# A change to a kernel

A Trainium2 kernel in Tile. Each change is traced through the code before it is run; then its result is given, and at the end why.

## The inputs

From the reference program:

~~~python
kernel_name = 'mk_conv_preact_d2_conv_nhwc64_2f6f09'
~~~

The reference program's inputs, by name, type and shape:

~~~text
x: float32 [1, 512, 512, 64]
L0_conv_sequence_mask: int32 [1, 512]
L0_conv_norm_w: float32 [64]
L0_conv_norm_b: float32 [64]
L0_conv_left_w: float32 [64, 64]
L0_conv_left_b: float32 [64]
L0_conv_right_w: float32 [64, 64]
L0_conv_right_b: float32 [64]
L0_conv_lgate_w: float32 [64, 64]
L0_conv_lgate_b: float32 [64]
L0_conv_rgate_w: float32 [64, 64]
L0_conv_rgate_b: float32 [64]
L0_conv_ogate_w: float32 [64, 64]
L0_conv_ogate_b: float32 [64]
L0_conv_onorm_w: float32 [64]
L0_conv_onorm_b: float32 [64]
L0_conv_out_w: float32 [64, 64]
L0_conv_out_b: float32 [64]
L1_conv_w_real: float32 [64, 64, 12, 12]
L1_conv_w_imag: float32 [64, 64, 12, 12]
~~~

## The kernel

This version passes the check below. Parts that the changes do not touch are left out, as marked.

~~~python
from contextlib import ExitStack
import numpy as np
import concourse.bass as bass
import concourse.tile as tile
from concourse import mybir
from concourse._compat import with_exitstack
F32 = mybir.dt.float32
I32 = mybir.dt.int32
AF = mybir.ActivationFunctionType
ALU = mybir.AluOpType
AX = mybir.AxisListType
PSUM = bass.MemoryType.PSUM
DRAM = bass.MemoryType.DRAM
P = 128
N = 512
C = 64
S = 4
HALF = N // 2
RB = 8
NB = N // RB
U = RB // 2
G = 32
MODES = 12
M2 = 2 * MODES
EPS = 1e-5
JC = 32
NJ = N // JC
K = 2 * P
# ... lines 29 to 32 left out
def conv_preact_kernel(ctx: ExitStack, tc: tile.TileContext, t: dict):
    nc = tc.nc
    x, out = t["x"], t["out"]
    const = ctx.enter_context(tc.tile_pool(name="const", bufs=1))
    dram = ctx.enter_context(tc.tile_pool(name="dram", bufs=1, space=DRAM))
# ... lines 38 to 41 left out
    mask_i32 = const.tile([P, 4], I32, name="mask_i32")
    nc.sync.dma_start(mask_i32, t["sequence_mask"].rearrange("o (b p) -> p (o b)", p=P))
    def load_const(name, shape):
        c = const.tile(shape, F32, name=name)
        nc.scalar.dma_start(c, t[name])
        return c
    rank_p = const.tile([P, 4], F32, name="rank_p")
    slot_t = const.tile([P, 4, 2 + M2], F32, name="slot_t")
    slot_row = const.tile([1, N], I32, name="slot_row")
# ... lines 51 to 56 stand in the diff
        def load_here(queue, name, shape):
            c = xp.tile(shape, F32, name=name)
            queue.dma_start(c, t[name])
            return c
        table = load_here(nc.scalar, "c_table", [P, 4, 2 + M2])
# ... lines 62 to 65 left out
        center = load_const("c_center", [P, P])
# ... lines 67 to 70 left out
        nc.sync.dma_start(few_i, t["c_iota"][:, : NJ // 2])
# ... lines 72 to 75 left out
        nc.tensor.matmul(cum_ps[:, 0:4], tri, valid, start=True, stop=True)
        nc.tensor.matmul(cum_ps[:, 4:8], ones, valid, start=True, stop=True)
        cum = xp.tile([P, 8], F32, name="cum")
        nc.vector.tensor_copy(cum, cum_ps)
        for b in range(1, 4):
# ... lines 81 to 86 stand in the diff
        nc.vector.scalar_tensor_tensor(d, cum[:, 0:4], -1.0, rest, ALU.add, ALU.subtract)
        nc.vector.tensor_mul(d, d, valid)
        nc.vector.tensor_add(rank_p, d, rest)
        hot = xp.tile([P, 4, N], F32, name="hot")
        def mark(sb):
            for b in range(4):
                one = slice(sb * P, (sb + 1) * P)
                nc.vector.tensor_scalar(hot[:, b, one], iota[:, one], rank_p[:, b : b + 1], None, ALU.is_equal)
        mark(0)
        for sb in range(4):
# ... lines 97 to 105 left out
            nc.vector.tensor_scalar(base, slot_t[:, sb, 0:1], float(NJ), None, ALU.mult)
            nc.vector.tensor_scalar(src_i[:, sb, :], iota[:, :NJ], base, None, ALU.add)
# ... lines 108 to 112 left out
        nc.vector.tensor_scalar(slot_row, row_ps, float(K), None, ALU.min)
    weights, biases = {}, {}
    def load_weights(pool, queue):
# ... lines 116 to 121 left out
        loaded = []
# ... lines 123 to 127 left out
        ):
            raw = pool.tile([P, P], F32, name="raw_" + name)
# ... lines 130 to 138 left out
        def make(keep, slots=None):
            with tc.tile_pool(name="wps", bufs=2, space=PSUM) as wps:
                for name, nw, nb, raw, b, k in loaded:
# ... lines 142 to 147 left out
                    weights[name] = home.tile([P, P], F32, name="w_" + name)
# ... lines 149 to 193 left out
    def group_norm_affine(keep, sets, each, name, with_mean=lambda: None, with_variance=lambda ab: None):
# ... lines 195 to 197 left out
        with tc.tile_pool(name="gn_" + name, bufs=1) as gp, tc.tile_pool(
            name="gnp_" + name, bufs=1, space=PSUM
        ) as gps:
# ... lines 201 to 224 left out
            rs = rsqrt(gp, var_ps, 1.0 / n, EPS, [P, groups])
# ... lines 226 to 232 left out
    def spectral(ab2, mode):
        with tc.tile_pool(name="sw", bufs=1) as sw, tc.tile_pool(name="sps", bufs=1, space=PSUM) as sps, tc.tile_pool(
            name="spq", bufs=2, space=PSUM
        ) as spq:
# ... lines 237 to 273 left out
            of = sw.tile([P, MODES, P], F32, name="of")
# ... lines 275 to 283 left out
            for hb in range(4):
                hs = slice(hb * P, (hb + 1) * P)
# ... lines 286 to 296 left out
    def general(gc):
        lr_d = dram.tile([2, 2, C, N, HALF], F32, name="lr_d")
        gate_d = dram.tile([2, C, N, HALF], F32, name="gate_d")
        tri_d = dram.tile([2, C, N, HALF], F32, name="tri_d")
# ... lines 301 to 304 left out
        with tc.tile_pool(name="wprep", bufs=1) as wp:
# ... lines 306 to 311 left out
        with tc.tile_pool(name="mprep", bufs=1) as mp:
# ... lines 313 to 317 left out
            mk = mp.tile([P, 4], I32, name="mk")
# ... lines 319 to 331 left out
        with tc.tile_pool(name="st1", bufs=1) as sp:
            stats = sp.tile([P, G, NCH, 6], F32, name="stats1")
            with tc.tile_pool(name="st1x", bufs=3) as xp:
# ... lines 335 to 350 left out
        def layer_norm_sums(ps_pool, sq_pool, var, u, src):
            cps = ps_pool.tile([P, N], F32, name="center_ps", tag="a")
            nc.tensor.matmul(cps, center, src, start=True, stop=True)
            sq = sq_pool.tile([P, N], F32, name="sq")
# ... lines 355 to 357 left out
        def layer_norm_rstd(pool, var):
# ... lines 359 to 362 left out
            rs = pool.tile([P, U * 4 * 2], F32, name="ln_rs")
# ... lines 364 to 374 left out
        with tc.tile_pool(name="bx", bufs=3) as xp, tc.tile_pool(name="bg", bufs=3) as gp, tc.tile_pool(
            name="bw", bufs=3
        ) as wk, tc.tile_pool(name="bo", bufs=2) as op, tc.tile_pool(name="bpa", bufs=3, space=PSUM) as pa, tc.tile_pool(
            name="bpv", bufs=1, space=PSUM
        ) as pv, tc.tile_pool(name="bpp", bufs=4, space=PSUM) as pp:
# ... lines 380 to 412 left out
                    nc.tensor.matmul(ops, weights["ogate"], xn, start=True, stop=True)
# ... lines 414 to 425 left out
        with tc.tile_pool(name="cin", bufs=3) as ip, tc.tile_pool(name="cout", bufs=3) as op, tc.tile_pool(
            name="cps", bufs=6, space=PSUM
        ) as pp:
# ... lines 429 to 453 left out
        with tc.tile_pool(name="st2", bufs=1) as sp:
            stats = sp.tile([P, G, NB, 6], F32, name="stats2")
            with tc.tile_pool(name="dx", bufs=3) as xp, tc.tile_pool(name="dt", bufs=3) as tp, tc.tile_pool(
# ... lines 457 to 506 left out
        with tc.tile_pool(name="ex", bufs=4) as xp, tc.tile_pool(name="ei", bufs=4) as ip, tc.tile_pool(
            name="eps", bufs=6, space=PSUM
        ) as pp:
            for q in range(NB):
                xt = xp.tile([P, RB, S, C], F32, name="ex_t")
                flat = xt.rearrange("p h s c -> p h (s c)")
# ... lines 513 to 520 left out
    def compact(fc):
        left_d = dram.tile([C, K, K], F32, name="left_d")
        right_d = dram.tile([C, K, K], F32, name="right_d")
        u_d = dram.tile([P, K + 1, 2, C], F32, name="u_d")
        modes_d = dram.tile([N, M2, C], F32, name="modes_d")
        tri_d = dram.tile([C, K, K], F32, name="tri_d")
        tiles = x.rearrange("o h (k j) c -> (o h k) (j c)", k=NJ)
# ... lines 528 to 534 left out
        def gather(dst, src, idx, r, jc):
            nc.gpsimd.indirect_dma_start(
                out=dst, out_offset=None, in_=src, in_offset=bass.IndirectOffsetOnAxis(ap=idx[:, r, jc : jc + 1], axis=0)
            )
        def slots_of(engine, jc, first=0, last=JC):
            regs = []
            for k in range(first, last, 16):
                _, some = nc.values_load_multi_w_load_instructions(
                    slot_row[0:1, jc * JC + k : jc * JC + min(k + 16, last)], engines=(engine,), min_val=0, max_val=K,
                    skip_runtime_bounds_check_because="a rank is not negative, and the minimum with K was taken",
                )
                regs += some
            return regs
        with tc.tile_pool(name="xc", bufs=1) as cp:
            xc = cp.tile([P, K + 1, 2, C], F32, name="xc")
            with tc.tile_pool(name="f1", bufs=1) as sp, tc.tile_pool(name="f1x", bufs=2) as xp, tc.tile_pool(
                name="f1y", bufs=4
            ) as yp, tc.tile_pool(name="f1p", bufs=6, space=PSUM) as pt, tc.manual_schedule():
# ... lines 553 to 566 left out
                for jc in range(NJ):
                    if jc % quarter == 0:
                        stats = sp.tile([P, 1, 16 * quarter, 6], F32, name="stats1c")
                    for r in range(4):
                        flat = xgs[jc][1][r].rearrange("p j c -> p (j c)")
# ... lines 572 to 590 left out
            with tc.tile_pool(name="fn", bufs=2) as np_, tc.tile_pool(name="fw", bufs=2) as wk, tc.tile_pool(
                name="fr", bufs=3
            ) as rp, tc.tile_pool(name="fg", bufs=1) as sp, tc.tile_pool(name="fo", bufs=5) as op, tc.tile_pool(
                name="fpt", bufs=2, space=PSUM
            ) as pt, tc.tile_pool(name="fpc", bufs=1, space=PSUM) as pc, tc.tile_pool(
                name="fpp", bufs=1, space=PSUM
            ) as pp, tc.manual_schedule():
                groups = K // 4
                totals, rss, rbs, xns, todo = {}, {}, {}, {}, []
# ... lines 600 to 608 left out
                def centered(q):
                    cps = pc.tile([P, 8, C], F32, name="cc_ps")
                    for i in range(4):
                        nc.tensor.matmul(
                            cps[:, 2 * i : 2 * i + 2, :], gts(q)[:, i * P : (i + 1) * P], center, start=True, stop=True
                        )
                    sq = wk.tile([P, 8, C], F32, name="sqc")
                    nc.scalar.activation(sq, cps, AF.Square)
                    k, n = divmod(q, QB)
                    if n == 0:
                        totals[k] = rp.tile([P, QB * 8], F32, name="total")
                    return sq, totals[k][:, 8 * n : 8 * n + 8]
                def factors(k):
# ... lines 622 to 647 left out
                for q in range(-lead - 1, groups):
# ... lines 649 to 662 left out
                    if live(lead):
                        sq, total = centered(q + lead)
# ... lines 665 to 679 left out
                    if live(0):
                        for side, dst in enumerate((left_d, right_d)):
                            nc.sync.dma_start(
                                dst[:, 4 * q : 4 * q + 4, :].rearrange("c j k -> c (j k)"),
                                res[side * C : (side + 1) * C].rearrange("c j r k -> c (j r k)"),
                            )
        rows_of = {}
        with tc.tile_pool(name="rb", bufs=2) as rp, tc.tile_pool(name="rbp", bufs=2, space=PSUM) as rps:
            for name in ("ogate", "out"):
                wide = rp.tile([P, P], F32, name="wide_" + name, tag="wide")
                nc.vector.tensor_copy(wide, biases[name].to_broadcast([P, P]))
                ps = rps.tile([P, C], F32, name="row_" + name, tag="row")
                nc.tensor.matmul(ps, wide, ident[:, :C], start=True, stop=True)
                rows_of[name] = fc.tile([P, C], F32, name="bias_row_" + name)
                nc.vector.tensor_copy(rows_of[name], ps)
        nc.gpsimd.dma_start(u_d[:, K, 0, :], rows_of["out"])
        nc.gpsimd.dma_start(u_d[:, K, 1, :], rows_of["out"])
        center_x = fc.tile([P, P], F32, name="center_x")
        gate_x = fc.tile([P, P], F32, name="gate_x")
        nc.vector.tensor_scalar(center_x, center, ab1[:, 0:1], None, ALU.mult)
        nc.vector.tensor_scalar(gate_x, weights["ogate"], ab1[:, 0:1], None, ALU.mult)
        with tc.tile_pool(name="tri", bufs=1) as trp:
            places = trp.tile([P, K * 2 * C], F32, name="places")
            dst_i = fc.tile([P, 4, NJ // 2], I32, name="dst_i")
            base = fc.tile([P, 4], F32, name="dst_base")
            nc.vector.tensor_scalar(base, rank_p, float(NJ // 2), None, ALU.mult)
            for b in range(4):
                nc.vector.tensor_scalar(dst_i[:, b, :], few_i, base[:, b : b + 1], None, ALU.add)
            mask_s = fc.tile([P, K], F32, name="mask_s")
            mask_own = fc.tile([P, 2], F32, name="mask_own")
            with tc.tile_pool(name="mk", bufs=1) as mk, tc.tile_pool(name="mkp", bufs=1, space=PSUM) as mps:
                mask_ps = mps.tile([P, K], F32, name="mask_ps")
                for b in range(2):
                    wide = mk.tile([P, P], F32, name=f"wide{b}")
# ... lines 714 to 724 stand in the diff
                name="tpo", bufs=3, space=PSUM
            ) as ps_o, tc.manual_schedule():
                raws, turned_c, sides_c = {}, {}, {}
                def load_sides(c):
                    for name, src in (("left", left_d), ("right", right_d)):
                        raws[name, c] = ip.tile([P, 2, K], F32, name=name + "_raw")
                        nc.sync.dma_start(raws[name, c], src[c].rearrange("(p b) k -> p b k", b=2))
                def turn_sides(c):
                    for name in ("left", "right"):
                        raw = raws.pop((name, c))
                        tps = turned_c[name, c] = ps_t.tile([P, 2, K], F32, name="side_ps")
                        for kb in range(2):
                            for b in range(2):
                                nc.tensor.transpose(
                                    tps[:, kb, b * P : (b + 1) * P], raw[:, b, kb * P : (kb + 1) * P], ident
                                )
                def keep_sides(c):
                    lt = tp.tile([P, 2, K], F32, name="left_t")
                    nc.vector.tensor_copy(lt, turned_c.pop(("left", c)))
                    rt = tp.tile([P, 2, K], F32, name="right_t")
                    tps = turned_c.pop(("right", c))
# ... lines 746 to 751 left out
                def product(c):
                    lt, rt = sides_c.pop(c)
                    ps = ps_o.tile([P, 2, K], F32, name="tri_c_ps")
# ... lines 755 to 757 left out
                                ps[:, b, :], lt[:, kb, b * P : (b + 1) * P], rt[:, kb, :], start=(kb == 0), stop=(kb == 1)
                            )
                    out_t = op.tile([P, 2, K], F32, name="tri_t")
                    for b in range(2):
                        nc.vector.scalar_tensor_tensor(
# ... lines 763 to 768 stand in the diff
                    if c + 2 < C:
                        turn_sides(c + 2)
                    if 0 <= c + 1 < C:
                        keep_sides(c + 1)
                    if c >= 0:
# ... lines 774 to 785 stand in the diff
                nc.scalar.dma_start(col_basis, t["c_table"][:, :, 2:])
                turn = lp.tile([P, P], F32, name="turn")
                nc.scalar.dma_start(turn, t["c_turn"])
                last_basis = lp.tile([P, 8, M2], F32, name="last_basis")
                nc.scalar.dma_start(last_basis, t["c_last_basis"])
                last_mask = lp.tile([P, M2], F32, name="last_mask")
# ... lines 792 to 800 stand in the diff
                def columns(h, pool):
                    q = P if h < 3 else P - JC
                    by = modes_t.rearrange("p (m k) c -> p m (k c)", k=2)
                    ps = pool.tile([P, 4, P], F32, name="t_ps").rearrange("p i k -> p (i k)")[:, : MODES * M2]
                    ps = ps.rearrange("p (m n) -> p m n", m=MODES)
# ... lines 806 to 810 left out
                def fetch(h):
                    q = P if h < 3 else P - JC
                    (nc.scalar if h == 3 else nc.sync).dma_start(modes_t[:q], modes_d[h * P : h * P + q])
                spread_e = places[:, 7 * 64 * C - 8 * 2 * MODES * M2 : 7 * 64 * C]
                spread_e = spread_e.rearrange("p (j k m n) -> p j k m n", j=8, k=2, m=MODES)
                def prepare(some):
                    for i in some:
                        nc.scalar.mul(spread_e[:, :, i // MODES, i % MODES, :], last_basis, last_mask[:, i : i + 1])
                free = 3 * 64 * C + C * MODES * MODES
                buffers = [place(7)[:, JC:], places[:, free : free + JC * C].rearrange("p (n c) -> p n c", c=C)]
                buffers += [place(2)[:, r * JC : (r + 1) * JC] for r in range(2)]
                ranked = [h.rearrange("s (k j) c -> (s k) (j c)", k=NJ // 2) for h in x1_h]
                tiles_left = [(jc, b) for jc in range(NJ) for b in range(4)]
                fetched = {}
                def fetch_rows(i):
                    jc, b = tiles_left[i]
                    fetched[jc, b] = buffers[i % AHEAD]
                    gather(fetched[jc, b].rearrange("p j c -> p (j c)"), ranked[jc // 8], dst_i, b, jc % 8)
# ... lines 829 to 871 stand in the diff
                            nc.tensor.transpose(tps[:, i, :], flat[:, o : o + P], ident)
                        xts[s] = tp.tile([P, 4, P], F32, name="xt_c")
                        nc.scalar.activation(xts[s], tps, AF.Identity, bias=ab1[:, 2:3])
                    def times(pool, name, s, w):
                        ps = pool.tile([P, 8, C], F32, name=name)
# ... lines 877 to 908 stand in the diff
                            totals[k % 2][:, 8 * (n - 1) : 8 * (n + 1)], sqs.pop(s // 2), AX.X, ALU.add
                        )
                    def root(k):
                        rss[k] = small.tile([P, SIZE * 8], F32, name="rs_n")
                        nc.scalar.activation(rss[k], totals[k % 2], AF.Sqrt, bias=eps, scale=1.0 / C)
                    def load(k, r):
                        jc, half = units[k]
# ... lines 916 to 925 stand in the diff
                            u = us[jc][:, 16 * (c % 2) : 16 * (c % 2) + 16, c // 2, :]
                        else:
                            u = rows_of["out"].unsqueeze(1).to_broadcast([P, 16, C])
                        nc.gpsimd.tensor_mul(zs[k, c], zs[k, c], u)
                    def added(k, c):
                        xr = x_of(k)[:, 16 * c : 16 * c + 16, :]
                        nc.gpsimd.tensor_add(xr, xr, zs.pop((k, c)))
                    def finished():
                        z = zs.pop((last, 3))
                        made = [ps_c.tile([P, 8, C], F32, name="c_ps") for _ in range(2)]
                        for i, ps in enumerate(made):
                            u = bias_ps["out"].unsqueeze(1).to_broadcast([P, 8, C])
                            nc.vector.tensor_mul(ps, z[:, 8 * i : 8 * i + 8, :], u)
                        for i, ps in enumerate(made):
                            xr = x_of(last)[:, 48 + 8 * i : 56 + 8 * i, :]
                            nc.vector.tensor_add(xr, xr, ps)
                    def store(k, r):
                        jc, half = units[k]
                        b = 2 * half + r
                        nc.sync.dma_start(
                            x1_h[jc // 8][b * P : (b + 1) * P, (jc % 8) * JC : (jc % 8 + 1) * JC, :].rearrange("p j c -> p (j c)"),
                            x_of(k)[:, r * JC : (r + 1) * JC].rearrange("p j c -> p (j c)"),
                        )
                    def transform(k, r):
                        jc, half = units[k]
                        if k % 2 == 0 and r == 0:
                            fs[jc] = ps_f.tile([P, N], F32, name="f_ps")
                        for g in range(4):
                            o = r * JC + 8 * g
                            nc.tensor.matmul(
                                fs[jc][32 * g : 32 * g + 32, :], hb[:, 2 * half + r, :],
                                x_of(k)[:, o : o + 8, :].rearrange("p j c -> p (j c)"),
                                start=(k % 2 == 0 and r == 0), stop=(k % 2 == 1 and r == 1), tile_position=(0, 32 * g),
                            )
                    def save(jc):
                        ft = places[:, 7 * 64 * C + M2 * C : 7 * 64 * C + 32 * C].rearrange("p (j c) -> p j c", c=C)
                        nc.scalar.copy(ft.rearrange("p j c -> p (j c)"), fs.pop(jc))
                        if jc == NJ - 1:
                            ps = ends[0].rearrange("p m n -> p (m n)")
                            for j in range(8):
                                for k in range(2):
                                    e = spread_e[:, j, k].rearrange("p m n -> p (m n)")
                                    nc.tensor.matmul(
                                        ps[k * C : (k + 1) * C], ft[:, j, :], e,
                                        start=False, stop=(j == 7), tile_position=(0, k * C),
                                    )
                            return
                        for g in range(4):
                            o = jc * JC + 8 * g
                            queue = nc.scalar if jc == NJ - 2 else nc.sync
                            queue.dma_start(modes_d[o : o + 8].rearrange("j m c -> m j c"), ft[32 * g : 32 * g + M2])
                    def statistics(k, groups):
                        if k % 4 == 0 and 0 in groups:
                            st[k // 4] = s1.tile([P, G, 4, 6], F32, name="stats2c", bufs=2)
                        for g in groups:
                            nc.vector.bn_stats(st[k // 4][:, g, k % 4, :], x_of(k)[:, :, 2 * g : 2 * g + 2])
                    def join_means(i):
                        means, m2, n, _ = chunks(sets, st[i])
                        nc.vector.tensor_reduce(sum_ps[0], means, AX.X, ALU.add)
                        nc.vector.tensor_reduce(sum_ps[1], m2, AX.X, ALU.add)
                        less_mean(means, sum_ps[0], n)
                    def join_squares(i):
                        means = chunks(sets, st[i])[0]
                        nc.scalar.activation(means, means, AF.Square)
                        nc.scalar.copy(sets[0][:, :, i], sum_ps[0])
                    def join_rest(i):
                        means, _, _, count = chunks(sets, st[i])
                        between = s1.tile([P, G], F32, name="between")
                        nc.vector.tensor_reduce(between, means, AX.X, ALU.add)
# ... lines 995 to 1111 stand in the diff
                                nc.sync.dma_start(
                                    wide[part * C : (part + 1) * C, o], t[name][:, o].rearrange("c o m n -> c o (m n)")
                                )
                with tc.tile_pool(name="lq", bufs=1) as qp, tc.tile_pool(name="lx0", bufs=1) as xp0, tc.tile_pool(
                    name="lx1", bufs=1
                ) as xp1, tc.tile_pool(name="lx2", bufs=1) as xp2:
                    xps = (xp0, xp1, xp2)
                    picks = qp.tile([P, MODES, 3 * 36], F32, name="picks")
                    for i, xp in enumerate(xps):
                        buffers += [xp.tile([P, JC, C], F32, name=f"lx_t{i}_{j}") for j in range((2, 2, 1)[i])]
                        if i > 0:
                            buffers += [place(i - 1)[:, r * JC : (r + 1) * JC] for r in range(2)]
                    spare = places[:, 7 * 64 * C - 8 * 2 * MODES * M2 : 7 * 64 * C]
                    buffers += [spare[:, i * JC * C : (i + 1) * JC * C].rearrange("p (n c) -> p n c", c=C) for i in range(2)]
# ... lines 1126 to 1135 left out
                    with tc.tile_pool(name="sps", bufs=1, space=PSUM) as sps:
# ... lines 1137 to 1144 left out
                        def join_modes(ab):
                            nc.vector.tensor_add(v[:, 0], sums[:, :, :MODES], turned[:, :, MODES:])
                            nc.vector.tensor_sub(v[:, 1], turned[:, :, :MODES], sums[:, :, MODES:])
                            for k in range(2):
                                h = slice(k * C, (k + 1) * C)
                                one = v[h, k, 0, 0:1]
# ... lines 1151 to 1178 left out
                    def back_columns(jb, pq, pt, first):
                        it = parts[:, jb // 2, : 256 * 16].rearrange("p (j o) -> p j o", o=16)
                        for g2 in range(2):
# ... lines 1182 to 1190 left out
                            for i in range(2):
                                g = 2 * g2 + i
                                src = pair[i].rearrange("p m k o -> p (m k) o")
                                for k, q in enumerate(qs):
                                    dst = q[:, :, 6 * g : 6 * g + 6].rearrange("p o r -> p r o")
# ... lines 1196 to 1200 left out
                        for o4 in range(4):
# ... lines 1202 to 1205 left out
                            dst = it[:, (jb % 2) * P : (jb % 2 + 1) * P, 4 * o4 : 4 * o4 + 4].rearrange("p j o -> p o j")
# ... lines 1207 to 1210 left out
                    with tc.tile_pool(name="lpq0", bufs=4, space=PSUM) as pq, tc.tile_pool(
# ... lines 1212 to 1214 left out
                    with tc.tile_pool(name="lpq", bufs=2, space=PSUM) as pq, tc.tile_pool(
                        name="lpt", bufs=2, space=PSUM
                    ) as pt, tc.tile_pool(name="lps", bufs=4, space=PSUM) as pp:
# ... lines 1218 to 1243 left out
    with tc.If(rows_with_mask < K + 1) as few:
        with tc.tile_pool(name="fconst", bufs=1) as fc:
            compact(fc)
    with few.Else():
        with tc.tile_pool(name="gconst", bufs=1) as gc:
            general(gc)
def _constants():
    half = np.arange(P) // C
# ... lines 1252 to 1311 left out
~~~

## The check

Each version is built for the chip and then run in the instruction-level simulator with its race detector on. The run must end, and the outputs must be finite and agree with the reference within bounds. A version can fail by a data race, a semaphore race, a deadlock, NaN or inf, wrong values, a read of memory that it has not written, or a refusal by the build. The simulator fills memory that was never written with NaN and refuses most reads of bytes that still belong to an earlier tile. Tile gives a tile its slot at its first write; tiles of one tag take their slots in the order in which the code first writes them, while other ready work may be reordered; a deadlock over slots is found when the kernel is built.

## Change 1, to the kernel above

~~~diff
--- before.py
+++ after.py
@@ -51,6 +51,7 @@
     src_i = const.tile([P, 4, NJ], I32, name="src_i")
     few_i = const.tile([P, NJ // 2], F32, name="few_i")
     n_i = const.tile([1, 1], I32, name="n_i")
+    n_f = const.tile([1, 1], F32, name="n_f")
     with tc.tile_pool(name="ix", bufs=1) as xp, tc.tile_pool(
         name="ixp", bufs=1, space=PSUM
     ) as xps, tc.manual_schedule():
@@ -81,6 +82,7 @@
             nc.vector.tensor_add(cum[:, 4 + b : 5 + b], cum[:, 4 + b : 5 + b], cum[:, 3 + b : 4 + b])
         nc.vector.tensor_add(cum[:, 1:4], cum[:, 1:4], cum[:, 4:7])
         nc.vector.tensor_copy(n_i, cum[0:1, 7:8])
+        nc.vector.tensor_copy(n_f, cum[0:1, 7:8])
         rest = xp.tile([P, 4], F32, name="rest")
         nc.vector.scalar_tensor_tensor(rest, table[:, :, 0], cum[:, 7:8], cum[:, 0:4], ALU.add, ALU.subtract)
         d = xp.tile([P, 4], F32, name="rank_d")
@@ -714,11 +716,33 @@
                     nc.vector.tensor_copy(wide, slot_t[:, b, 1:2].to_broadcast([P, P]))
                     nc.tensor.matmul(mask_ps[:, b * P : (b + 1) * P], wide, ident, start=True, stop=True)
                 nc.vector.tensor_copy(mask_s, mask_ps)
+                past = mk.tile([1, N], I32, name="past")
+                nc.vector.tensor_scalar(past, slot_row, n_f, float(K), ALU.is_ge, ALU.mult)
+                nc.vector.tensor_max(slot_row, slot_row, past)
                 own = mk.tile([P, 2, P], F32, name="own")
                 nc.vector.tensor_mul(
                     own, mask_s.rearrange("p (q b) -> p b q", b=2), ident.unsqueeze(1).to_broadcast([P, 2, P])
                 )
                 nc.vector.tensor_reduce(mask_own, own, AX.X, ALU.add)
+            SIZE = 8
+            LEAD = 13
+            EARLY = 15
+            RING = 5
+            PARTS = K * 2 // 64
+            units = [(jc, half) for jc in range(NJ) for half in ((1, 0) if jc < NJ - 1 else (0, 1))]
+            line = [0, "p0", "p1", "p2"]
+            for k in range(1, len(units)):
+                line.append(k)
+                if k % 2 == 1 and k > 1 and 2 + k // 2 < PARTS:
+                    line.append(f"p{2 + k // 2}")
+            parts_at = {int(one[1:]): i for i, one in enumerate(line) if isinstance(one, str)}
+            at = {one: i for i, one in enumerate(line) if not isinstance(one, str)}
+            part_of = {i: q for q, i in parts_at.items()}
+            unit_of = {i: k for k, i in at.items()}
+            total_g = len(line) * SIZE
+            order = (0, 1, 3, 4, 2)
+            def place(i):
+                return places[:, i * 64 * C : (i + 1) * 64 * C].rearrange("p (n c) -> p n c", c=C)
             with tc.tile_pool(name="ti", bufs=5) as ip, tc.tile_pool(name="tt", bufs=3) as tp, tc.tile_pool(
                 name="to", bufs=4
             ) as op, tc.tile_pool(name="tpt", bufs=5, space=PSUM) as ps_t, tc.tile_pool(
@@ -763,6 +787,11 @@
                             out_t[:, b], ps[:, b, :], mask_own[:, b : b + 1], mask_s, ALU.mult, ALU.mult
                         )
                     nc.sync.dma_start(tri_d[c].rearrange("(p b) i -> p b i", b=2), out_t)
+                def load_first(r):
+                    jc, half = units[0]
+                    dst = place(order[0])[:, r * JC : (r + 1) * JC].rearrange("p j c -> p (j c)")
+                    nc.vector.memset(dst[:, :1], 0.0)
+                    gather(dst, tiles, src_i, 2 * half + r, jc)
                 for c in range(4):
                     load_sides(c)
                 for c in range(-2, C):
@@ -774,12 +803,8 @@
                         product(c)
                     if 4 <= c + 6 < C:
                         load_sides(c + 6)
-            SIZE = 8
-            LEAD = 13
-            RING = 5
-            first = K * 2 // 64
-            units = [(jc, half) for jc in range(NJ) for half in ((1, 0) if jc < NJ - 1 else (0, 1))]
-            total_g = (first + len(units)) * SIZE
+                    if c in (C // 2, 3 * C // 4):
+                        load_first(c // (3 * C // 4))
             with tc.manual_schedule(), tc.tile_pool(name="late", bufs=1) as lp:
                 sets = chunk_sets(lp, 8)
                 col_basis = lp.tile([P, 4, M2], F32, name="col_basis")
@@ -792,9 +817,6 @@
                 nc.scalar.dma_start(last_mask, t["c_last_mask"])
                 sums = lp.tile([P, MODES, M2], F32, name="sums")
                 nc.vector.memset(sums, 0.0)
-                order = (0, 1, 3, 4, 2)
-                def place(i):
-                    return places[:, i * 64 * C : (i + 1) * 64 * C].rearrange("p (n c) -> p n c", c=C)
                 wide = places[:, 3 * 64 * C : 3 * 64 * C + C * MODES * MODES].rearrange("p (a b) -> p a b", a=C)
                 parts = wide.rearrange("p a b -> p (a b)").rearrange("p (k f) -> p k f", k=2)
                 modes_t = places[:, 7 * 64 * C : 7 * 64 * C + M2 * C].rearrange("p (m c) -> p m c", c=C)
@@ -829,43 +851,38 @@
                 ends = []
                 transposed = ExitStack()
                 ps_t = transposed.enter_context(tc.tile_pool(name="np_t", bufs=2, space=PSUM))
-                with tc.tile_pool(name="np_x", bufs=LEAD + 2) as tp, tc.tile_pool(name="np_q", bufs=2) as sqp, tc.tile_pool(
+                with tc.tile_pool(name="np_x", bufs=EARLY + 2) as tp, tc.tile_pool(name="np_q", bufs=2) as sqp, tc.tile_pool(
                     name="np_s", bufs=3
                 ) as small, tc.tile_pool(name="oz", bufs=4) as zp, tc.tile_pool(
                     name="o1", bufs=1
-                ) as s1, tc.tile_pool(name="np_n", bufs=1, space=PSUM) as ps_n, tc.tile_pool(name="opf", bufs=1, space=PSUM) as ps_f, ExitStack() as products:
-                    ps_y = products.enter_context(tc.tile_pool(name="np_b", bufs=2, space=PSUM))
-                    ps_c = ps_w = None
-                    both = lp.tile([P, P], F32, name="both")
-                    for h in range(2):
-                        hs = slice(h * C, (h + 1) * C)
-                        nc.vector.tensor_copy(both[hs, :C], center[hs, hs])
-                        nc.vector.tensor_copy(both[hs, C:], weights["out"][hs, hs])
+                ) as s1, tc.tile_pool(name="np_n", bufs=1, space=PSUM) as ps_n, tc.tile_pool(
+                    name="opf", bufs=1, space=PSUM
+                ) as ps_f, tc.tile_pool(name="np_c", bufs=2, space=PSUM) as ps_c, tc.tile_pool(
+                    name="np_w", bufs=2, space=PSUM
+                ) as ps_w:
                     scratch = ps_n.tile([P, 4, P], F32, name="scratch")
                     sum_ps = [scratch[:, 3, i * G : (i + 1) * G] for i in range(2)]
                     bias_ps = {"out": scratch[:, 2, :C], "ogate": scratch[:, 2, C:]}
                     for name, ps in bias_ps.items():
                         nc.vector.tensor_copy(ps, rows_of[name])
                     totals = [scratch[:, i, : SIZE * 8] for i in range(2)]
-                    factors = [scratch[:, i, SIZE * 8 :] for i in range(2)]
                     eps = lp.tile([P, 1], F32, name="eps")
                     nc.vector.memset(eps, EPS)
                     xts, rss, sqs, us, zs, fs, st = {}, {}, {}, {}, {}, {}, {}
                     last = len(units) - 1
-                    products_t = [place(6).rearrange("p n c -> p (n c)")[:, i * 2 * N : (i + 1) * 2 * N] for i in range(4)]
                     def x_of(k):
                         return place(order[k % RING])
-                    def load_product(q):
+                    def load_product(s):
+                        xts[s] = tp.tile([P, 4, P], F32, name="xt_c")
+                        o = (part_of[s // SIZE] * SIZE + s % SIZE) // 2 * 4 * N + s % 2 * N
                         for h in range(2):
                             nc.sync.dma_start(
-                                products_t[q % 4][h * C : (h + 1) * C],
-                                tri_d.rearrange("c j i -> c (j i)")[:, (2 * q + h) * 2 * N : (2 * q + h + 1) * 2 * N],
+                                xts[s][h * C : (h + 1) * C].rearrange("p i k -> p (i k)"),
+                                tri_d.rearrange("c j i -> c (j i)")[:, o + 2 * h * N : o + (2 * h + 1) * N],
                             )
                     def transpose(s):
                         k, n = divmod(s, SIZE)
-                        if k < first:
-                            return
-                        flat = x_of(k - first).rearrange("p n c -> p (n c)")
+                        flat = x_of(unit_of[k]).rearrange("p n c -> p (n c)")
                         tps = ps_t.tile([P, 4, P], F32, name="t_ps")
                         for i in range(4):
                             o = (8 * n + 2 * i) * C
@@ -877,32 +894,14 @@
                         for i in range(4):
                             nc.tensor.matmul(ps[:, 2 * i : 2 * i + 2, :], xts[s][:, i, :], w, start=True, stop=True)
                         return ps
-                    def centered(s):
-                        if s >= first * SIZE:
-                            return times(ps_c, "c_ps", s, center_x)
-                        ps = ps_y.tile([P, 2, 4, P], F32, name="y_ps")
-                        q, e = divmod(s, 2)
-                        of = products_t[q % 4][:, e * N : (e + 1) * N].rearrange("p (i k) -> p i k", i=4)
-                        for i in range(4):
-                            for h in range(2):
-                                hs = slice(h * C, (h + 1) * C)
-                                nc.tensor.matmul(ps[:, h, i, :], of[hs, i, :], both[hs], start=True, stop=True)
-                        xts[s] = tp.tile([P, 4, P], F32, name="xt_c")
-                        return ps
-                    def raw(s):
-                        return xts[s].rearrange("p h (i c) -> p (h i) c", c=C).rearrange("p (h i) c -> p h i c", h=2)
-                    def of_pair(t, e):
-                        return t.rearrange("p (h e i) c -> p h e i c", h=2, e=2)[:, :, e]
+                    def in_pair(t, e):
+                        return t.rearrange("p (h e i) c -> p e i h c", h=2, e=2)[:, e]
                     def squared(s, cps):
                         n = s % SIZE
                         if n % 2 == 0:
                             sqs[s // 2] = sqp.tile([P, 16, C], F32, name="sq_c")
                         sq = sqs[s // 2][:, 8 * (n % 2) : 8 * (n % 2) + 8, :]
-                        if s >= first * SIZE:
-                            nc.scalar.activation(sq, cps, AF.Square)
-                        else:
-                            nc.scalar.activation(of_pair(sqs[s // 2], n % 2), cps[:, :, :, :C], AF.Square)
-                            nc.scalar.copy(raw(s), cps[:, :, :, C:])
+                        nc.scalar.activation(sq, cps, AF.Square)
                     def summed(s):
                         k, n = divmod(s, SIZE)
                         nc.vector.tensor_reduce(
@@ -916,10 +915,16 @@
                         gather(
                             x_of(k)[:, r * JC : (r + 1) * JC].rearrange("p j c -> p (j c)"), tiles, src_i, 2 * half + r, jc
                         )
-                    def load_u(jc):
+                    waiting = []
+                    def plan_u(jc):
+                        def some(k, regs=[]):
+                            if k % 16 == 0:
+                                regs[:] = slots_of(mybir.EngineType.SP, jc, k, k + 16)
+                            for j in range(k, k + 2):
+                                slot = regs[j % 16]
+                                nc.sync.dma_start(us[jc][:, j], u_d[:, bass.ds(slot, 1)].rearrange("p o r c -> p (o r) c"))
                         us[jc] = place(5 + jc % 2).rearrange("p (j r) c -> p j r c", r=2)
-                        for j, slot in enumerate(slots_of(mybir.EngineType.SP, jc)):
-                            nc.sync.dma_start(us[jc][:, j], u_d[:, bass.ds(slot, 1)].rearrange("p o r c -> p (o r) c"))
+                        waiting.extend(lambda k=k: some(k) for k in range(0, JC, 2))
                     def gated(k, c):
                         jc, half = units[k]
                         if half == 0:
@@ -995,117 +1000,117 @@
                         nc.vector.scalar_tensor_tensor(
                             sets[1][:, :, i], sum_ps[1], 1.0 / count, between, ALU.mult, ALU.add
                         )
-                    loaded = 0
+                    loads = {}
+                    for u in range(1, len(units)):
+                        at_k = max(at[u] - 3, at[u - 5] + 2 if u >= 5 else 0)
+                        loads[at_k * SIZE + 3], loads[at_k * SIZE + 6] = (u, 0), (u, 1)
+                    assert len(loads) == 2 * len(units) - 2
+                    plans = {}
+                    for jc in range(NJ):
+                        after = [parts_at[min(jc, PARTS - 1)]] + [at[units.index((jc - 2, 0))] for _ in range(jc >= 2)]
+                        plans.setdefault((max(after) + 1) * SIZE + 4, []).append(jc)
                     for s in range(-LEAD, total_g + 2 * SIZE):
                         k, n = divmod(s, SIZE)
-                        v = k - first
+                        v = unit_of.get(k, last + k - len(line) + 1 if k >= len(line) else None)
+                        by_age = [unit_of.get(k - i) for i in range(3)]
                         def held(i):
-                            return 0 <= v - i < len(units)
-                        while loaded < K // 8 and 2 * loaded - LEAD - 5 <= s:
-                            load_product(loaded)
-                            loaded += 1
-                        if s + LEAD < total_g:
+                            return by_age[i] is not None
+                        if (s + EARLY) // SIZE in part_of:
+                            load_product(s + EARLY)
+                        if (s + LEAD) // SIZE in unit_of:
                             transpose(s + LEAD)
                         wps = cps = None
-                        if s + LEAD - 1 == first * SIZE:
-                            products.close()
-                            ps_c = products.enter_context(tc.tile_pool(name="np_c", bufs=2, space=PSUM))
-                            ps_w = products.enter_context(tc.tile_pool(name="np_w", bufs=2, space=PSUM))
                         if 0 <= s < total_g:
-                            wps = raw(s) if k < first else times(ps_w, "w_ps", s, gate_x)
+                            wps = times(ps_w, "w_ps", s, gate_x if k in unit_of else weights["out"])
                             del xts[s]
                         if 0 <= s + LEAD - 1 < total_g:
-                            cps = centered(s + LEAD - 1)
+                            one = center_x if (s + LEAD - 1) // SIZE in unit_of else center
+                            cps = times(ps_c, "c_ps", s + LEAD - 1, one)
                         if n in (0, 4) and held(1):
-                            transform(v - 1, n // 4)
+                            transform(by_age[1], n // 4)
                         if n % 2 == 0:
                             i, c = (0, n // 2 - 1) if n >= 2 else (1, 3)
                             if held(i):
-                                nc.scalar.activation(zs[v - i, c], zs[v - i, c], AF.Sigmoid)
-                        if n == 5 and 0 <= k + 1 < first + len(units):
+                                nc.scalar.activation(zs[by_age[i], c], zs[by_age[i], c], AF.Sigmoid)
+                        if n == 5 and 0 <= k + 1 < len(line):
                             root(k + 1)
                         if cps is not None:
                             squared(s + LEAD - 1, cps)
-                        if n == 5 and held(1) and v % 2 == 0:
-                            save(units[v - 1][0])
-                        if n == 3 and held(2) and v % 4 == 1:
-                            join_squares(v // 4 - 1)
+                        if n == 5 and held(1) and by_age[1] % 2 == 1:
+                            save(units[by_age[1]][0])
+                        joined = held(2) and by_age[2] % 4 == 3
+                        if n == 3 and joined:
+                            join_squares(by_age[2] // 4)
                         if n % 2 == 1:
                             i, c = (0, (n - 3) // 2) if n >= 3 else (1, 3)
-                            if held(i) and (v - i, c) != (last, 3):
-                                gated(v - i, c)
+                            if held(i) and (by_age[i], c) != (last, 3):
+                                gated(by_age[i], c)
                             elif held(i):
                                 finished()
                         else:
                             i, c = (0, (n - 4) // 2) if n >= 4 else (1, 2 + n // 2)
-                            if held(i) and (v - i, c) != (last, 3):
-                                added(v - i, c)
-                        if 0 <= v + 3 < len(units):
-                            if n == 3:
-                                load(v + 3, 0)
-                            if n == 6:
-                                load(v + 3, 1)
+                            if held(i) and (by_age[i], c) != (last, 3):
+                                added(by_age[i], c)
+                        if s in loads:
+                            load(*loads[s])
                         if (v, n) in ((last - 2, 3), (last - 1, 3), (last, 3)):
                             fetch_rows(len(fetched))
                         if v == last and 2 <= n < 6:
                             prepare(range(6 * n - 12, 6 * n - 6))
                         if n >= 3 and held(1):
-                            statistics(v - 1, range(4 * (n - 3), 4 * (n - 2)))
+                            statistics(by_age[1], range(4 * (n - 3), 4 * (n - 2)))
                         if n < 3 and held(2):
-                            statistics(v - 2, range(4 * (n + 5), 4 * (n + 6)))
-                        if held(2) and v % 4 == 1:
+                            statistics(by_age[2], range(4 * (n + 5), 4 * (n + 6)))
+                        if joined:
                             if n == 2:
-                                join_means(v // 4 - 1)
+                                join_means(by_age[2] // 4)
                             if n == 4:
-                                join_rest(v // 4 - 1)
+                                join_rest(by_age[2] // 4)
                         if 0 <= s + LEAD - 2 < total_g and (s + LEAD - 2) % 2 == 1:
                             summed(s + LEAD - 2)
                         if n == 7 and k + 1 in rss:
-                            nc.vector.reciprocal(factors[(k + 1) % 2] if k + 1 < first else rss[k + 1], rss[k + 1])
+                            nc.vector.reciprocal(rss[k + 1], rss[k + 1])
                         if wps is not None:
                             c, odd = divmod(n, 2)
                             if not odd:
                                 z = zp.tile([P, 16, C], F32, name="z_t")
-                            if k < first:
-                                rs = factors[k % 2][:, 16 * c : 16 * c + 16].rearrange("p (h e i) -> p h e i", h=2, e=2)
-                                rs = rs[:, :, odd].unsqueeze(3).to_broadcast([P, 2, 4, C])
-                                nc.vector.tensor_mul(of_pair(z, odd), wps, rs)
+                            rs = rss[k][:, 8 * n : 8 * n + 8]
+                            if k in part_of:
+                                rs = rs.rearrange("p (i h) -> p i h", h=2).unsqueeze(3).to_broadcast([P, 4, 2, C])
+                                nc.vector.tensor_mul(in_pair(z, odd), wps.rearrange("p (i h) c -> p i h c", h=2), rs)
                             else:
-                                rs = rss[k][:, 8 * n : 8 * n + 8].unsqueeze(2).to_broadcast([P, 8, C])
-                                nc.vector.tensor_mul(z[:, 8 * odd : 8 * odd + 8, :], wps, rs)
-                            if odd:
-                                if k < first:
-                                    bias = rows_of["out"].unsqueeze(1).to_broadcast([P, 16, C])
-                                    nc.gpsimd.tensor_add(z, z, bias)
-                                else:
-                                    nc.vector.tensor_add(z, z, bias_ps["ogate"].unsqueeze(1).to_broadcast([P, 16, C]))
-                                if k < first:
-                                    j = JC * k + 8 * c
-                                    nc.sync.dma_start(
-                                        u_d[:, j : j + 8].rearrange("p j r c -> p (j r c)"), z.rearrange("p n c -> p (n c)")
-                                    )
-                                else:
-                                    zs[v, c] = z
+                                nc.vector.tensor_mul(
+                                    z[:, 8 * odd : 8 * odd + 8, :], wps, rs.unsqueeze(2).to_broadcast([P, 8, C])
+                                )
+                            if odd and k in part_of:
+                                nc.gpsimd.tensor_add(z, z, rows_of["out"].unsqueeze(1).to_broadcast([P, 16, C]))
+                                j = JC * part_of[k] + 8 * c
+                                nc.sync.dma_start(
+                                    u_d[:, j : j + 8].rearrange("p j r c -> p (j r c)"), z.rearrange("p n c -> p (n c)")
+                                )
+                            elif odd:
+                                nc.vector.tensor_add(z, z, bias_ps["ogate"].unsqueeze(1).to_broadcast([P, 16, C]))
+                                zs[v, c] = z
                         if n == 7 and held(0) and v < last:
                             store(v, 0)
-                        if n == 3 and held(1) and v - 1 < last:
-                            store(v - 1, 1)
-                        if n == 6 and v - 1 == last:
+                        if n == 3 and held(1) and by_age[1] < last:
+                            store(by_age[1], 1)
+                        if n == 6 and by_age[1] == last:
                             for r in range(2):
                                 store(last, r)
-                        if s == first * SIZE:
-                            load_u(0)
-                        if n == 4 and v % 2 == 0 and 0 <= v < len(units) - 2:
-                            load_u(v // 2 + 1)
-                        if n == 6 and v % 8 == 0 and 0 < v < len(units):
+                        for jc in plans.get(s, ()):
+                            plan_u(jc)
+                        if waiting:
+                            waiting.pop(0)()
+                        if n == 6 and held(0) and v % 8 == 0 and v > 0:
                             fetch(v // 8 - 1)
-                        if n == 6 and v % 8 == 3 and 8 < v < len(units):
+                        if n == 6 and held(0) and v % 8 == 3 and v > 8:
                             columns(v // 8 - 1, ps_t)
                         if (v, n) == (last, 2):
                             fetch(3)
                         if (v, n) == (last, 7):
                             ends.append(columns(3, ps_t))
-                        i = s - (first + last - 1) * SIZE - 3
+                        i = s - (len(line) - 2) * SIZE - 3
                         if 0 <= i < 8:
                             o = slice(i * C // 8, (i + 1) * C // 8)
                             for part, name in enumerate(("w_real", "w_imag")):
~~~

### Trace

1. Hunks in order.
- `n_f`, F32 [1,1] in const, is copied from `cum[0:1, 7:8]`.
- `past` in pool `mk` rewrites `slot_row`.
- The constants, `line`, `at`, `part_of`, `unit_of` and `place` move above the product phase.
- `load_first` gathers unit 0 at c = 32 and c = 48.
- `np_x` grows from 15 to 17 buffers. `np_b`, `both`, `factors` and `products_t` go, and `np_c` and `np_w` open at once.
- `load_product` writes `xt_c` directly, and `in_pair` replaces `of_pair`.
- `plan_u` spreads the u loads over trips.
- The main loop is re-indexed by `by_age`, `loads` and `plans`.

2. The line. `PARTS` = 8, `NJ` = 16, and there are 32 units. Appending gives 0, p0, p1, p2, 1, 2, 3, p3, 4, 5, p4, 6, 7, p5, 8, 9, p6, 10, 11, p7, 12 ... 31. At k = 13, 2 + 6 = 8 stops the parts. The length is 40 and `total_g` is 320. Parts sit at 1, 2, 3, 7, 10, 13, 16, 19. Some unit positions: unit 1 at 4, 5 at 9, 9 at 15, 13 at 21, 31 at 39.

3. `slot_row`. Does a column now pick an unwritten u? Valid columns have rank at most their own index, so column block jc needs parts up to min(jc, 7). An unmasked column has rank at least n. `ALU.is_ge` with `n_f`, times 256, then the max sends it to K. `u_d[:, K]` holds `rows_of["out"]`. The old result for such a column was a zero product, centred to zero, plus the same bias, so the value agrees. `n_f` is written after the running sums reach column 7. The pointer scalar is fp32 and lies on partition 0 like its input, with K as an fp32 immediate. The integers stay below 2^24.

4. `load_first`. c = 32 gives 32 // 48 = 0 and c = 48 gives 1. Both halves of unit 0 land in `place(0)`, with the source indices that `load` would use. `memset` then gather on the same bytes is a tracked overwrite. Nothing else touches `places` in that phase. The first reader is `transpose(0)` at s = -13, in the later block.

5. Product layout. A pair is 8 columns of 256 rows, or 2048 elements. `o` = pair * 2048 + e * 512, and the slice for h starts 1024 h later. Chunk i of half h is therefore chunk 8h + 4e + i of the pair. `times` puts half h of chunk i at `ps[:, 2i + h]`. `in_pair` takes "(h e i)" to i, h, c at e, and `wps` is split "(i h)", so these match. `rss[k][:, 8n:8n+8]` is in ps order and is split "(i h)" too. `sq` is contiguous in ps order, so its sums agree. The store index j = 32q + 8c equals the pair number times 8.
The multiply has one PSUM tensor input, since the factor is now in SBUF.

6. Full-width weights. The old code used only the `[hs, hs]` blocks of `center` and `weights["out"]`; the new one uses all 128 rows. Off-diagonal blocks must be zero. `center_x`, made from `center`, already multiplies two-half data at full width, which settles `center`. The construction of `weights["out"]` is left out; its sibling `weights["ogate"]`, from the same loop, is used at full width as `gate_x`. This remains a small doubt.

7. x ring. `loads`: u = 1, 2, 3 at lines 1, 2, 3; u = 4 at 5; u = 5 at 6; u = 6 at 8; u = 17 at max(22, 22); u = 18 at 23. Keys are distinct, so the assertion holds. Transposes of a unit at line a begin at trip 3 of line a-2, while its loads are at trips 3 and 6 of line a-3 or, for the first ring, earlier still relative to their use. At the tightest point, `at[u-5] + 2`, trip 3 follows `statistics(by_age[2], ...)` at trip 2 and `store(..., 1)` one line earlier. No read of the old unit is left.

8. u timing. Plans: jc 0 at s = 20, jc 1 at 28, jc 2 at 44, jc 3 at 68, jc 8 at 180, jc 15 at 292. One pop moves two columns, so a block takes 16 trips: jc 0 in 20..35, jc 1 in 36..51, jc 2 in 52..67.
Is a read ahead of its write? Unit 1 is gated at s = 35 with c = 0, whose columns 0..15 were issued by 27. At s = 37, c = 1 needs columns issued by 35. Unit 3 reads at 51 and 53; its halves are issued by 43 and 51. Unit 30 reads at 307 and 309; its halves are issued by 299 and 307. The margin is thin but positive each time.
Overwriting: the last gate of jc-2 is at trip 1 of line a+1 and the plan at trip 4. The part's last store is at trip 7 of its line, before its plan.
Each `plan_u` call makes its own `regs` list, refreshed at k = 0 and 16, so blocks cannot mix.

9. Ages. A unit followed by a part must still finish. `by_age[1]` looks at line k-1 whatever line k is, so transform, gate, add and store run during the part. `joined` for unit 3 (line 6) holds at line 8: the statistics at trip 2 precede `join_means` in code, then squares at 3 and rest at 4. `save` follows unit 7 at line 13 trip 5 and `fetch(0)` is at line 14 trip 6. Past the end, k = 40 gives v = 32 and `by_age[1]` = 31, which serves `finished` and the final stores. `v % 8` is evaluated only behind `held(0)`.

10. Slots of `xt_c`. Live indices are at most s..s+15, so 16 tiles against 17 buffers. Allocation is out of index order at a boundary: ..., 5, 8, 6, 9, 7, 10. Would index 23 at s = 8, 17 allocations after index 8, need index 8, which is read only later in that trip? Under strict rotation it would. Slots come from a free pool, though, and indices up to 7 are already released, leaving 15 live, so one is free. For these tiles PE and SP each wait only on earlier trips.

11. PSUM. `np_t` 2, `np_n` 1, `opf` 1, `np_c` 2 and `np_w` 2 make 8 banks, each tile 2 KiB. `finished` takes two `c_ps` when no centring is left.

12. SBUF. Printed late tiles: 131072 + 34816 + 8192 + 768 + 16384 + 6272 = 197504 bytes. Visible `late`, `gconst`-like `fc` and const tiles add roughly 12 to 13 KiB. The limit is about 212992 by the Trainium skill's SBUF page. Net growth is 4096 less 512 for `both`. Left-out tiles prevent a total, so this is a real but unproven risk.

13. Tail reuse. `fetch_rows(1)` at s = 307 writes into place 5, whose last gate (unit 29) is at 305. `prepare` begins at line 39 trip 2, after unit 30's last gate at trip 1. The weight loads start at 38 * 8 + 3 = 307, after unit 28's last statistics at 306.

14. Weighing. No fault was found. The riskiest new access is the u read of unit 1 at s = 35 and 37, closed by the plan key `(max(after) + 1) * SIZE + 4` with two columns per trip. Residual doubts are SBUF space, first of all, then slot rotation. The forecast is a pass.

Verdict before the run: it passes the check (chance of passing: 82 in 100).

### Result

The version passed the check. It also gave the right result on a Trainium2 chip.

## Why change 1 passed

A near version produced NaN or inf:

~~~text
NonfiniteError: u_d_203 has 16384 nan elements, 100%
~~~

From that version to this one:

~~~diff
--- before.py
+++ after.py
@@ -52,4 +52,5 @@
     few_i = const.tile([P, NJ // 2], F32, name="few_i")
     n_i = const.tile([1, 1], I32, name="n_i")
+    n_f = const.tile([1, 1], F32, name="n_f")
     with tc.tile_pool(name="ix", bufs=1) as xp, tc.tile_pool(
         name="ixp", bufs=1, space=PSUM
@@ -82,4 +83,5 @@
         nc.vector.tensor_add(cum[:, 1:4], cum[:, 1:4], cum[:, 4:7])
         nc.vector.tensor_copy(n_i, cum[0:1, 7:8])
+        nc.vector.tensor_copy(n_f, cum[0:1, 7:8])
         rest = xp.tile([P, 4], F32, name="rest")
         nc.vector.scalar_tensor_tensor(rest, table[:, :, 0], cum[:, 7:8], cum[:, 0:4], ALU.add, ALU.subtract)
@@ -715,4 +717,7 @@
                     nc.tensor.matmul(mask_ps[:, b * P : (b + 1) * P], wide, ident, start=True, stop=True)
                 nc.vector.tensor_copy(mask_s, mask_ps)
+                past = mk.tile([1, N], I32, name="past")
+                nc.vector.tensor_scalar(past, slot_row, n_f, float(K), ALU.is_ge, ALU.mult)
+                nc.vector.tensor_max(slot_row, slot_row, past)
                 own = mk.tile([P, 2, P], F32, name="own")
                 nc.vector.tensor_mul(
~~~

The easiest place to break is the read `u_d[:, bass.ds(slot, 1)]` in `plan_u`. The previous kernel wrote all 8 parts of `u_d` before its first `load_u`. Now p3 to p7 are produced between units, and of the parts the plan for block `jc` waits only for part `min(jc, PARTS - 1)`. A valid column has rank at most its own index, so that part covers it. An invalid column has rank at least n, which may lie in a part not yet produced.

The new lines close this. `past` is K wherever `slot_row` is at least `n_f`, and `nc.vector.tensor_max(slot_row, slot_row, past)` sends those columns to entry K, filled earlier from `rows_of["out"]`. That is the right value, because the masked product is zero and leaves only the bias.

The near version lacks exactly `n_f`, `past` and the max. Its message reports 16384 NaN elements, 100%: one `u_d[:, slot]` read is 128 × 2 × 64 = 16384, so one whole entry was unwritten. The message names no slot or block; an early block's invalid column is the likely reader. The rule comes from the code's ordering together with the check's statement that unwritten memory holds NaN. The passing version also gave the right result on a chip; no chip run of the near version is shown.

The trace in hindsight. The forecast was right, and step 3 decided it: it asked whether a column picks an unwritten u and closed that with the redirection to K. Its sentence "An unmasked column has rank at least n" is worded wrongly: it holds for an invalid, masked-out column, and its conclusion stands with that reading. Step 8 supplied the matching timing.

Step 7 is false where it says "for the first ring, earlier still relative to their use". Units 1 to 4 load at lines 1, 2, 3 and 5, with positions 4, 5, 6 and 8, so each is exactly at line a-3; only unit 0 is earlier.

Step 6 rested on left-out lines for `weights["out"]`, and step 12 could not form a total. The pass settles both, and also the slot doubt of step 10, which had leaned on the free pool.

To carry over. When a producer is split and interleaved with reads at run-time indices, bound the index of every reader, masked-out entries included, by what is written at that point. A value that is later unneeded or equals a constant still needs a written source.
